# A change to a kernel

A Trainium2 kernel in raw Bass. Each change is traced through the code before it is run; then its result is given, and at the end why.

## The inputs

From the reference program:

~~~python
kernel_name = 'mk_flamingo_gated_d1_seqx_r2_4460f4'
~~~

The reference program's inputs, by name, type and shape:

~~~text
x: float32 [4, 1024, 512]
ctx_1024: float32 [4, 1024, 512]
g_xattn: float32 [1]
g_ffn: float32 [1]
L0_ffn_w_gate: float32 [1536, 512]
L0_ffn_w_up: float32 [1536, 512]
L0_ffn_w_down: float32 [512, 1536]
~~~

## The kernel

This version passes the check below. Parts that the changes do not touch are left out, as marked.

~~~python
from contextlib import ExitStack
import concourse.bass as bass
import numpy as np
from concourse import mybir
ALU = mybir.AluOpType
ACT = mybir.ActivationFunctionType
AX = mybir.AxisListType
F32 = mybir.dt.float32
F16 = mybir.dt.float16
I16 = mybir.dt.int16
U16 = mybir.dt.uint16
B, T, H, NH, HD, I = 4, 1024, 512, 16, 32, 1536
# ... lines 13 to 20 left out
QPOW, KPOW = 2.0 ** -5, 2.0 ** -6
NQ = B * NH // 4
# ... lines 23 to 71 left out
            put(u + 7 + k, "wload", m, 12 + k)
            put(u + 9 + k, "wround", m, k)
            put(u + 9 + k, "wscaled", m, k)
            put(u + 10 + k, "wturn", m, k)
            put(u + 11 + k, "wstore", m, k)
    return jobs
NORM_TILES = {10: (0, 1), 12: (2, 3, 4), 14: (5, 6), 15: (7,)}
class Step:
    def __init__(self, g):
        self.g = g
        self.hf, self.s = hf, s = g // 8, g % 8
        self.p, self.qc = p, qc = hf // 2, hf % 2
        w = 8 * qc + s
        self.inside = 0 <= hf < NHALF
        m = g + 8 + LEAD
        self.hm, self.im = m // 8, m % 8
        self.maxima = 0 <= self.hm < NHALF
        self.out = hf - 1 if s == (3 if hf == NHALF else 4) and 1 <= hf <= NHALF else None
        self.turn = None
        if w == 8 and 0 <= p and p + 2 < NQ:
# ... lines 92 to 98 stand in the diff
        if 0 <= p and p + 2 < NQ and w in (0, 2, 6, 8, 10, 14):
            k = (0, 2, 6, 8, 10, 14).index(w)
            self.rope = (p + 2, k // 3, k % 3)
        elif -10 <= g <= -5:
            self.rope = (1, (g + 10) // 3, (g + 10) % 3)
        self.add = hf - 1 if s == 5 and 1 <= hf < NHALF else None
        self.norm = []
        if 2 <= p + 3 < NQ:
            self.norm += [(p + 3, i) for i in NORM_TILES.get(w, ())]
        if g < -7:
            self.norm += [(1, 2 * (g + 11)), (1, 2 * (g + 11) + 1)] if g < -8 else [(1, 6), (1, 7)]
        self.norm.sort()
        self.load_context = p + 2 if w == 1 and 1 <= p and p + 2 < NQ else None
        self.load_columns = p + 3 if w == 6 and 0 <= p and p + 3 < NQ else None
        self.store_parts = None
        if w == 9 and 0 <= p and p + 2 < NQ:
# ... lines 115 to 121 stand in the diff
        self.store = p - 1 if w == 7 and 1 <= p <= NQ else None
        last, inside = hf == NHALF - 1, self.inside and hf < NHALF - 1
        self.sum = (hf, s // 2) if last and s % 2 == 1 else (hf, {1: 0, 4: 2, 7: 1}[s]) if inside and s % 3 == 1 else None
        self.accumulate = (hf, s // 6, s - 1) if inside and s in (3, 6) else None
        self.dens = None
        if s == 6 and inside:
            self.dens = (hf, 0)
        elif s in (1, 2) and 1 <= hf < NHALF:
            self.dens = (hf - 1, s)
        elif last and s in (3, 5, 7):
            self.dens = (hf, s // 2 - 1)
        elif hf == NHALF and s == 1:
            self.dens = (hf - 1, 3)
        self.num_out = hf - 1 if s == 1 and 1 <= hf <= NHALF else None
        self.den_out = hf - 1 if s == (2 if hf == NHALF else 3) and 1 <= hf <= NHALF else None
        self.stats = None
        if w >= 14 and 0 <= p < NQ:
            self.stats = (p, 0, w - 14)
        elif w == 0 and 1 <= p <= NQ:
            self.stats = (p - 1, 0, 2)
        elif p == NQ and 5 <= w < 8:
            self.stats = (p - 1, 1, w - 5)
        elif 6 <= w < 9 and 1 <= p < NQ:
# ... lines 145 to 147 left out
def all_steps():
# ... lines 149 to 152 left out
    for i, st in enumerate(steps):
        if 8 * st.qc + st.s == 8 and 1 <= st.p <= NQ and st.p % 4 == 0:
# ... lines 155 to 164 left out
    found = [("x", n) for n in range(8)]
    for u in range(48):
        if x_tile(u) is not None:
            found.append(("x", x_tile(u)))
        found += [j for j in TILE_JOBS.get(u, []) if j[0] == "wturn"]
    return found
BESIDE = turned_beside_gate()
BESIDE_NO = {job: n for n, job in enumerate(BESIDE)}
def unit_uses():
    uses = [("turn", 0, 1), ("turn", 0, 0)]
    for st in STEPS:
        if st.maxima:
            uses += [("max", st.hm, 2 * st.im), ("max", st.hm, 2 * st.im + 1)]
        if st.out is not None:
            uses.append(("out", st.out))
        if st.turn is not None:
            uses.append(("turn", *st.turn))
        uses += [j for j in st.side if j[0] == "wturn"]
    return uses
UNIT_USES = unit_uses()
# ... lines 185 to 190 stand in the diff
    return 16 * hm + u + 1
def den_no(hf, n):
    return 3 * hf + n + 1
def sum_no(hf, n):
    return 3 * hf + (1, 3, 2)[n]
def rope_no(p, w):
    return 1 if p == 0 else 2 * p + w
def w_no(m, k):
    return 12 * m + k + 1
def wsc_no(m, n):
    return n if m == 0 else 4 + 6 * (m - 1) + n
ALL = 9
ALL_NO = {n: ALL * (k + 1) for k, n in enumerate(("w0", "x_row", "w1", "w2", "g_row", "h_row", "u_row", "o_row"))}
R1, R2 = 9, 9
class Arena:
    def __init__(self, nc):
        self.nc, self.at, self.end = nc, (nc.sbuf_base + 63) // 64 * 64, nc.sbuf_usable_end // 64 * 64
    def __call__(self, name, shape, dt):
        size = int(np.prod(shape[1:])) * {F32: 4, F16: 2, I16: 2, U16: 2}[dt]
        t = self.nc.alloc_sbuf_tensor_at(name, shape, dt, offset=self.at)
# ... lines 211 to 213 left out
class Kernel:
    def __init__(self, nc, ctx, x, ctx_in, gx, gf, wg, wu, wd, cos_d, sin_d, id_d, bias_d, out):
# ... lines 216 to 224 left out
        self.bias_s = nc.dram_tensor("bias_scratch", (4 * NH, T), F16).ap()
        self.part_d = [[nc.dram_tensor(f"part{i}{j}_scratch", shape, F16).ap() for j, shape in enumerate(((2, 2, 128, 512), (2, 1, 128, T)))]
# ... lines 227 to 229 left out
        self.wt_d = [[nc.dram_tensor(f"wt{m}{j}_scratch", (128, OT, H), F16).ap() for j in range(2)] for m in range(3)]
# ... lines 231 to 236 left out
        self.tg = A("tg", [128, 2], F32)
        self.half = A("half", [128, 8], F32)
# ... lines 239 to 248 left out
        self.turned = A("turned", [32, 128], F32)
# ... lines 250 to 264 left out
        self.QA = [A(f"QA{i}", [128, 2, 4, 512], F16) for i in range(2)]
        self.KA = [A(f"KA{i}", [128, 4, T], F16) for i in range(2)]
        self.Pb = [A(f"P{i}", [128, 4, 512], F32) for i in range(NP)]
        at = A.at - 2 * 8192
        self.bias = nc.alloc_sbuf_tensor_at("bias", [32, T], F32, offset=at)
# ... lines 270 to 288 left out
        A.at = x_and_w
# ... lines 290 to 297 left out
        self.hi = [A(f"hi{i}", [128, T], F16) for i in range(2)]
        self.lo = [A(f"lo{i}", [128, T], F16) for i in range(2)]
        gq_at = A.end - 2 * OT * N
        self.gq = nc.alloc_sbuf_tensor_at("gq", [128, OT, N], I16, offset=gq_at)
        A.at = early
        self.Wg = [A(f"Wg{i}", [128, OT, H], F16) for i in range(2)]
        self.xf = [A(f"xf{i}", [128, H], F32) for i in range(NXF)]
        A.at = start
# ... lines 306 to 317 left out
        A.at = gt_at
        self.Wd = [A(f"Wd{i}", [128, OT, H], F16) for i in range(2)]
        assert A.at <= gq_at
        A.at = start
        self.uf = [A(f"uf{i}", [128, GW], F32) for i in range(NUF)]
        self.uq = [A(f"uq{i}", [128, GW], I16) for i in range(NUQ)]
        self.oh = [A(f"oh{i}", [128, OT, 512], F16) for i in range(2)]
        self.ol = [A(f"ol{i}", [128, OT, 512], F16) for i in range(2)]
        self.oq = [A(f"oq{i}", [128, 512], I16) for i in range(2)]
        self.xr2 = [A(f"xr2{i}", [128, H], F32) for i in range(NXR)]
        assert A.at <= gt_at
        A.at = x2s_at
        self.wl.append(A("wl3", [128, 512], F32))
        self.prt = [self.ol[0][:, 4 * i:4 * i + 4, :].rearrange("p a n -> p (a n)").bitcast(F32) for i in range(2)]
        self.pab = [self.ol[1][:, 2 * i:2 * i + 2, :].rearrange("p a n -> p (a n)").bitcast(I16) for i in range(2)]
        def sem(name):
            return ctx.enter_context(nc.semaphore(name))
        self.d_id, self.d_g, self.d_cs, self.d_bias = sem("d_id"), sem("d_g"), sem("d_cs"), sem("d_bias")
        self.d_cg = [sem(f"d_cg{i}") for i in range(3)]
        self.d_xg = [sem(f"d_xg{i}") for i in range(4)]
# ... lines 338 to 343 stand in the diff
        self.d_wl = [sem(f"d_wl{i}") for i in range(NWL)]
        self.d_wh = [[sem(f"d_wh{i}{j}") for j in range(2)] for i in range(2)]
        self.d_Wg, self.d_Wd = sem("d_Wg"), sem("d_Wd")
        self.d_Wu = [sem(f"d_Wu{i}") for i in range(2)]
        self.d_xf = [sem(f"d_xf{i}") for i in range(NXF)]
        self.d_ev = [sem(f"d_ev{i}") for i in range(NEV)]
        self.d_gt = [sem(f"d_gt{i}") for i in range(NGT)]
        self.d_uf = [sem(f"d_uf{i}") for i in range(NUF)]
        self.d_xr = [sem(f"d_xr{i}") for i in range(NXR)]
        self.d_out = [sem(f"d_out{i}") for i in range(NXR)]
        self.pe_turn, self.pe_max = sem("pe_turn"), sem("pe_max")
        self.pe_score, self.pe_pv, self.pe_den = sem("pe_score"), sem("pe_pv"), sem("pe_den")
        self.pe_tden, self.pe_tnum, self.pe_wturn = sem("pe_tden"), sem("pe_tnum"), sem("pe_wturn")
        self.pe_tx, self.pe_prj, self.pe_down = sem("pe_tx"), sem("pe_prj"), sem("pe_down")
        self.a_tg, self.a_bias = sem("a_tg"), sem("a_bias")
        self.a_xn, self.a_hi, self.a_exp = sem("a_xn"), sem("a_hi"), sem("a_exp")
        self.a_num, self.a_den, self.a_wh = sem("a_num"), sem("a_den"), sem("a_wh")
        self.a_wn, self.a_wi = sem("a_wn"), sem("a_wi")
        self.a_xhi, self.a_ev, self.a_gq = sem("a_xhi"), sem("a_ev"), sem("a_gq")
        self.a_sig, self.a_gab, self.a_uabs = sem("a_sig"), sem("a_gab"), sem("a_uabs")
        self.a_pab, self.a_uq, self.a_oh = sem("a_pab"), sem("a_uq"), sem("a_oh")
        self.v_aux, self.v_bias, self.v_st1, self.v_mv1 = sem("v_aux"), sem("v_bias"), sem("v_st1"), sem("v_mv1")
        self.v_rope0, self.v_lo, self.v_max, self.v_cm, self.v_row = sem("v_rope0"), sem("v_lo"), sem("v_max"), sem("v_cm"), sem("v_row")
        self.v_rec, self.v_x2, self.v_x2b = sem("v_rec"), sem("v_x2"), sem("v_x2b")
        self.v_sum, self.v_st2, self.v_mv2, self.v_ymax = sem("v_sum"), sem("v_st2"), sem("v_mv2"), sem("v_ymax")
        self.v_wmax, self.v_wsc, self.v_wmul, self.v_wrnd = sem("v_wmax"), sem("v_wsc"), sem("v_wmul"), sem("v_wrnd")
        self.v_wl, self.v_xc, self.v_xq, self.v_xlo = sem("v_wl"), sem("v_xc"), sem("v_xq"), sem("v_xlo")
        self.v_mx, self.v_sgq, self.v_gab, self.v_gmax = sem("v_mx"), sem("v_sgq"), sem("v_gab"), sem("v_gmax")
# ... lines 372 to 378 stand in the diff
    def bank(self, use, half):
        return self.quad[UNIT[use] % 2][:, 512 * half:512 * half + 512]
    def bank_release(self, use, half):
        n = UNIT[use] - 2
        while n >= 0:
            kind, *a = UNIT_USES[n]
            if kind == "max":
                return self.v_max, max_no(*a)
            if kind == "out":
                return (self.v_x2 if half else self.v_rec), a[0] + 1
            if kind == "turn":
                return self.v_lo, turn_no(*a, half)
            if half == 0:
                return self.v_wl, w_no(*a)
            n -= 2
        return None
    def beside_bank(self, job):
        z = BESIDE_NO[job] % 2
        return self.quad[3][:, 512 * z:512 * z + 512]
    def beside_release(self, job):
# ... lines 399 to 416 left out
QS = {n: k for k, n in enumerate(
# ... lines 418 to 424 left out
Q_NO = {n: k + 1 for k, n in enumerate(Q_OPS)}
# ... lines 426 to 437 left out
    return sum(GAB_ON_ACT[i] == GAB_ON_ACT[n] for i in range(n + 1))
def pab_no(n):
    return sum(PAB_ON_ACT[i] == PAB_ON_ACT[n] for i in range(n + 1))
def g2_tail():
    return range(48 - LATE, 52 - LATE), {n: 52 - LATE + n // 2 for n in range(48) if n % 2 == 1 and 52 - LATE + n // 2 < 48}
TODO = [(ch, ot) for ch in range(NCH) for ot in range(OT)]
def sync_program(e, K):
    def load_context(p):
        b, c = columns(p)
        if p >= 3:
            e.wait_ge(K.pe_pv, 16 * (p - 3) + 16)
        e.dma_start(K.cg[p % 3][:, :, :], K.cr[b, :, :, c]).then_inc(K.d_cg[p % 3], 16)
    def load_x_columns(p):
        b, c = columns(p)
        if p >= 4:
            e.wait_ge(K.g_x2, 2 * (p - 4) + 2)
        e.dma_start(K.xg[p % 4][:, :, :], K.xr[b, :, :, c]).then_inc(K.d_xg[p % 4], 16)
    def load_rows(n):
        if n >= NXL:
            e.wait_ge(K.v_st1, n - NXL + 1)
# ... lines 458 to 465 stand in the diff
        e.wait_ge(K.v_lo, turn_no(p, w, 1))
        e.dma_start(dst[1], K.lo[w][:, :].rearrange("r (c t) -> r c t", c=n)).then_inc(K.d_part[w], 16)
# ... lines 468 to 476 stand in the diff
            else:
# ... lines 478 to 487 stand in the diff
        row = K.QA[p % 2][100:101, qc, :, :].rearrange("o h (n q) -> o (h n) q", q=128)
        e.dma_start(row, K.crow[k][0:16, :]).then_inc(K.d_crow[k], 16)
    def load_weight(m, k):
        z, use, old = K.w_buffer(m, k)
        if (m, k) == (0, 0):
            e.wait_ge(K.v_st1, NT)
        if (m, k) == (1, 3):
            e.wait_ge(K.v_st2, 12 * NQ)
        if old is not None:
            m0, k0 = old
            if k0 < 12:
                e.wait_ge(K.v_wmax, w_no(m0, k0))
            else:
                e.wait_ge(K.g_wq, w_no(m0, k0 - 12))
        e.dma_start(K.wl[z][:, :], K.w_tile(m, k % 12)).then_inc(K.d_wl[z], 16)
    def store_weight(m, n):
        for i in range(2):
            if m < 2:
                dst, src = K.wt_d[m][i][:, n, :], K.wh[n % 2][i][:, :]
            else:
                ct, pc = n // 3, n % 3
                dst = K.wt_d[m][i][:, 4 * pc:4 * pc + 4, 128 * ct:128 * ct + 128]
                src = K.wh[n % 2][i][:, :].rearrange("p (a n) -> p a n", a=4)
# ... lines 511 to 514 left out
            e.dma_start(dst, src).then_inc(K.d_wh[n % 2][i], 16)
    def load_x(n):
        if n >= NXF:
            e.wait_ge(K.pe_tx, n - NXF + 1)
        if n % 8 == 0:
            e.wait_ge(K.d_x2s, 64 * (n // 8) + 64)
        e.dma_start(K.xf[n % NXF][:, :], K.x2_d[128 * n:128 * n + 128, :]).then_inc(K.d_xf[n % NXF], 16)
    e.dma_start(K.ident[:, :], K.id_d).then_inc(K.d_id, 16)
    e.dma_start(K.gg[:, 0:1], K.gx.rearrange("(a n) -> a n", a=1).to_broadcast([128, 1])).then_inc(K.d_g, 16)
    e.dma_start(K.gg[:, 1:2], K.gf.rearrange("(a n) -> a n", a=1).to_broadcast([128, 1])).then_inc(K.d_g, 16)
    load_context(0)
    e.dma_start(K.bias[:, :], K.bias_d).then_inc(K.d_bias, 16)
    e.dma_start(K.cos[:, :, :], K.cos_d).then_inc(K.d_cs, 16)
    e.dma_start(K.sin[:, :, :], K.sin_d).then_inc(K.d_cs, 16)
    for n in range(4):
        load_rows(n)
    load_x_columns(0)
    for n in range(4, 8):
        load_rows(n)
    load_context(1)
    load_x_columns(1)
    e.wait_ge(K.a_bias, 1)
# ... lines 537 to 546 stand in the diff
        if st.load_context is not None:
            load_context(st.load_context)
        if st.store_parts is not None:
            store_parts(*st.store_parts)
        if st.stack is not None:
            load_stack(*st.stack)
        if st.load_columns is not None:
            load_x_columns(st.load_columns)
        if st.rows is not None:
            write_rows(st.rows)
        if st.store is not None:
            p = st.store
            b, c = columns(p)
            if p == NQ - 1:
                e.wait_ge(K.v_x2b, 1)
            else:
                e.wait_ge(K.g_x2, 2 * p + 2)
            e.dma_start(K.x2r[b, :, :, c], K.x2s[:, :, :]).then_inc(K.d_x2s, 16)
        if st.ffn_loads:
            for h in range(2):
                for i in range(2):
                    e.wait_ge(K.d_wh[h][i], 16 * 6)
            e.wait_ge(K.d_st[1], 112 * 8)
# ... lines 570 to 679 left out
            e.wait_ge(K.v_out, m + 1)
            e.dma_start(K.out_rows[128 * m:128 * m + 128, :], K.xr2[m % NXR][:, :]).then_inc(K.d_out[m % NXR], 16)
    for k in range(NXR):
        e.wait_ge(K.d_out[k], 16 * len(range(k, NT, NXR)))
def tensor_program(e, K):
    ident = K.ident[:, :]
    def turn(p, w):
        use = ("turn", p, w)
        for half in range(2):
            if K.bank_release(use, half):
                e.wait_ge(*K.bank_release(use, half))
            if half == 0:
                if (p, w) == (0, 0):
                    e.wait_ge(K.v_rope0, 4)
                else:
                    e.wait_ge(K.g_rope, rope_no(p, w))
            for i in range(4):
                mm = e.transpose(K.bank(use, half)[:, 128 * i:128 * i + 128], K.t1[w][:, 4 * half + i, :], ident)
            mm.then_inc(K.pe_turn, 1)
    def row_max(hm, u, c):
# ... lines 700 to 707 stand in the diff
                      start=True, stop=True)
        if c == 1:
            mm.then_inc(K.pe_max, 1)
    def score(hf, kt, h):
        p, qc = hf // 2, hf % 2
        n = score_no(hf, kt, h)
        if n > 2:
            e.wait_ge(K.a_exp, n - 2)
        if kt == 0 and h == 0:
            e.wait_ge(K.d_crow[hf % 2], 16 * (hf // 2) + 16)
        e.matmul(K.score[h % 2], K.KA[p % 2][0:101, h, 128 * kt:128 * kt + 128],
                 K.QA[p % 2][0:101, qc, h, :], start=True, stop=True).then_inc(K.pe_score, 1)
    def turn_weight(m, n, ps):
        e.wait_ge(K.g_wq, w_no(m, n))
        for i in range(4):
            mm = e.transpose(ps[:, 128 * i:128 * i + 128], K.wq[n % NWQ][:, 128 * i:128 * i + 128], ident)
        mm.then_inc(K.pe_wturn, 1)
# ... lines 725 to 731 stand in the diff
            score(st.hf, st.s, 0)
            score(st.hf, st.s, 1)
        if st.maxima:
            row_max(st.hm, 2 * st.im, 0)
            row_max(st.hm, 2 * st.im, 1)
            row_max(st.hm, 2 * st.im + 1, 0)
        if st.inside:
            score(st.hf, st.s, 2)
        if st.maxima:
            row_max(st.hm, 2 * st.im + 1, 1)
        if st.inside:
            score(st.hf, st.s, 3)
        if before is not None and before.inside:
            hf, kt, p = before.hf, before.s, before.p
            if kt == 0 and hf > 0:
                e.wait_ge(K.a_num, hf)
            e.wait_ge(K.a_exp, score_no(hf, kt, 3))
            for h in range(4):
                mm = e.matmul(K.num[32 * h:32 * h + 32, :], K.cg[p % 3][:, kt, 32 * h:32 * h + 32],
                              K.Pb[before.g % NP][:, h, :], start=kt == 0, stop=kt == 7)
            mm.then_inc(K.pe_pv, 1)
        if st.out is not None:
            hf = st.out
            for half, src, sem, done in ((0, K.denT, K.a_den, K.pe_tden), (1, K.numT, K.a_num, K.pe_tnum)):
                ps = K.bank(("out", hf), half)
                e.wait_ge(*K.bank_release(("out", hf), half))
                e.wait_ge(sem, hf + 1)
                for i in range(4):
                    mm = e.transpose(ps[:, 128 * i:128 * i + 128], src[:, 128 * i:128 * i + 128], ident)
# ... lines 761 to 781 left out
        before = st
# ... lines 783 to 793 left out
    def project(k, W, wslot, cp, nq, between):
        z = k % nq
        for h in range(2):
# ... lines 797 to 805 left out
            for n, (w_, x_, c) in enumerate(terms):
# ... lines 807 to 838 left out
            m = 0
            for ot in range(OT):
                if i == 0:
                    e.wait_ge(K.v_ol, OT * ch + ot + 1)
                for o, r in ((K.oh, 0), (K.ol, 0), (K.oh, 1)):
                    mm = e.matmul(ps, o[k][:, ot, sl], K.Wd[r][:, ot, :], start=m == 0, stop=m == 3 * OT - 1)
                    m += 1
            mm.then_inc(K.pe_down, 1)
def scalar_program(e, K):
    def normalize(p, first, last):
        b = p // 4
        for i in range(first, last):
            n = 8 * b + i
            if i == 0:
                e.wait_ge(K.d_xg[p % 4], 16 * (p // 4) + 16)
                e.wait_ge(K.g_r1, R1 * b + R1)
                if p == 1:
                    e.wait_ge(K.v_rope0, 3)
                elif p > 1:
                    e.wait_ge(K.g_ropes, p - 1)
# ... lines 859 to 866 stand in the diff
        n = 8 * hf + kt
        e.wait_ge(K.pe_score, score_no(hf, kt, h))
        if h == 0 and n >= NP:
            m = n - NP
            e.wait_ge(K.pe_pv, m + 1)
            hm, km = m // 8, m % 8
            if hm < NHALF - 1 and km % 3 < 2:
                e.wait_ge(K.g_sum, 3 * hm + km // 3 + 1)
            elif hm < NHALF - 1:
                e.wait_ge(K.d_acc[km // 3], 16 * hm + 16)
            else:
                e.wait_ge(K.v_sum, m // 2 - 4 * (NHALF - 1) + 1)
        e.activation(K.Pb[pb][:, h, :], K.score[h % 2], ACT.Exp, scale=SCALE / (QPOW * KPOW)).then_inc(K.a_exp, 1)
    def high_weight(m, n, ps):
        e.wait_ge(K.pe_wturn, w_no(m, n))
        if 6 * m + n // 2 > 0:
            e.wait_ge(K.d_wh[n % 2][0], 16 * (6 * m + n // 2))
        e.activation(K.wh[n % 2][0][:, :], ps, ACT.Copy).then_inc(K.a_wh, 1)
    e.wait_ge(K.d_g, 32)
# ... lines 886 to 895 stand in the diff
            exponent(st.hf, st.s, 1)
        if st.num_out is not None:
            hf = st.num_out
            e.wait_ge(K.pe_pv, 8 * hf + 8)
            if hf == 0:
                e.wait_ge(K.a_tg, 1)
            else:
                e.wait_ge(K.pe_tnum, hf)
            e.activation(K.numT[:, :], K.num, ACT.Copy, scale=K.tg[:, 0:1]).then_inc(K.a_num, 1)
        if st.den_out is not None:
            hf = st.den_out
            e.wait_ge(K.pe_den, den_no(hf, 3 if hf == NHALF - 1 else 2))
            if hf > 0:
                e.wait_ge(K.pe_tden, hf)
            e.activation(K.denT[:, :], K.den, ACT.Copy).then_inc(K.a_den, 1)
        if st.inside:
            exponent(st.hf, st.s, 2)
            exponent(st.hf, st.s, 3)
        if st.turn is not None:
            turned(*st.turn, 0)
            turned(*st.turn, 1)
        for job in st.side:
            if job[0] == "wturn":
                high_weight(*job[1:], K.bank(job, 0))
            if job[0] == "wround":
# ... lines 921 to 924 left out
                e.activation(K.wi[:, :], K.wl[k % 3][:, :], ACT.Copy).then_inc(K.a_wi, 1)
            if job[0] == "wrounded":
                m, k = job[1:]
                e.wait_ge(K.a_wi, 2 * k + 1)
                e.activation(K.wl[k % 3][:, :], K.wi[:, :], ACT.Copy).then_inc(K.a_wi, 1)
            if job[0] == "wnorm_1":
                e.wait_ge(K.v_all, ALL_NO["w0"])
                e.activation(K.wmx[:, 2:3], K.wmx[:, 1:2], ACT.Copy, scale=1.0 / 256.0).then_inc(K.a_wn, 1)
            if job[0] == "wnorm_3":
                e.wait_ge(K.v_wsc, 4)
                e.activation(K.wsc[:, :], K.wsc[:, :], ACT.Copy, scale=K.wmx[:, 3:4]).then_inc(K.a_wn, 1)
        for p, i in st.norm:
            normalize(p, i, i + 1)
    def high_x(n):
        e.wait_ge(K.pe_tx, n + 1)
        src = K.beside_bank(("x", n)).rearrange("p (a n) -> p a n", a=4)
        e.activation(K.x_hi[:, :, 128 * n:128 * n + 128], src, ACT.Copy, bias=-MAGIC).then_inc(K.a_xhi, 1)
    def evict(k, nq):
# ... lines 943 to 946 left out
        e.activation(K.ev[k % NEV][:, :], K.quad[k % nq][:, :], ACT.Copy).then_inc(K.a_ev, 1)
# ... lines 948 to 964 left out
    def sigmoid(n, i):
# ... lines 966 to 969 left out
        e.activation(K.sgm[n % NSG][:, :], view(n), ACT.Sigmoid, scale=sg).then_inc(K.a_sig, 1)
    e.wait_ge(K.v_q, Q_NO["g_r"])
    for ot in range(OT):
        for cp in range(4):
            evict(48 + 4 * ot + cp, 4)
            for n in GATE_PLAN[4 * ot + cp]:
                if n < 48:
                    e.wait_ge(K.d_gt[n % NGT], 16 * (n // NGT) + 16)
                    e.activation(view(n), K.gt[n % NGT][:, :], ACT.Copy, scale=rg).then_inc(K.a_gq, 1)
# ... lines 979 to 991 left out
    for n in range(48):
# ... lines 993 to 995 left out
        e.activation(K.uq[n % NUQ][:, :], K.uf[uf_uses % NUF][:, :], ACT.Abs, scale=ru).then_inc(K.a_uabs, 1)
# ... lines 997 to 1004 left out
    def quantize_up(n):
# ... lines 1006 to 1011 left out
        e.activation(K.uq[n % NUQ][:, 0:512], K.uf[u % NUF][:, 0:512], ACT.Copy, scale=ru).then_inc(K.a_uq, 1)
    def high_o(n):
# ... lines 1014 to 1017 left out
        e.activation(K.oh[ch % 2][:, ot, :], K.oq[n % 2][:, :], ACT.Copy).then_inc(K.a_oh, 1)
# ... lines 1019 to 1023 left out
def vector_program(e, K):
    def row_stats(m):
        e.wait_ge(K.d_xl[m % NXL], 16 * (m // NXL) + 16)
        e.bn_stats(K.st1[m % 2][:, :], K.xl[m % NXL][:, :]).then_inc(K.v_st1, 1)
        e.wait_ge(K.v_st1, m + 1)
        e.bn_aggr(K.mv1[:, m, :], K.st1[m % 2][:, :]).then_inc(K.v_mv1, 1)
    def row_max(hm, u):
        cm = K.cm[hm % 2]
        e.wait_ge(K.pe_max, max_no(hm, u))
        if u == 0:
            if hm < 2:
                e.wait_ge(K.v_cm, hm + 1)
            else:
                e.wait_ge(K.v_row, 4 * hm - 4)
        e.tensor_reduce(cm[:, u:u + 1], K.quad[UNIT["max", hm, u] % 2][:, :], AX.X, ALU.max).then_inc(K.v_max, 1)
    def turn_rows(hm):
        e.wait_ge(K.v_max, max_no(hm, 15))
        if hm >= 2:
            e.wait_ge(K.d_crow[hm % 2], 16 * (hm // 2))
        for i in range(4):
            e.transpose(K.crow[hm % 2][:, 32 * i:32 * i + 32], K.cm[hm % 2][32 * i:32 * i + 32, :]).then_inc(K.v_row, 1)
# ... lines 1045 to 1052 stand in the diff
        if n % 8 == 0:
# ... lines 1054 to 1067 stand in the diff
    cb = K.cos[:, :, :].unsqueeze(2).to_broadcast([128, 8, 4, HD])
    sb = K.sin[:, :, :].unsqueeze(2).to_broadcast([128, 8, 4, HD])
    e.wait_ge(K.d_cs, 32)
    e.wait_ge(K.a_xn, 8)
    e.tensor_tensor(o1, v, cb, ALU.mult).then_inc(K.v_rope0, 1)
    e.wait_ge(K.g_rope, 1)
    e.tensor_tensor(o2[:, :, :, 0:16], v[:, :, :, 16:32], sb[:, :, :, 0:16], ALU.mult).then_inc(K.v_rope0, 1)
# ... lines 1075 to 1083 stand in the diff
        e.wait_ge(K.v_all, n + 1)
        for i in range(4):
            e.transpose(K.turned[:, 32 * i:32 * i + 32], K.spread[32 * i:32 * i + 32, :]).then_inc(K.v_all, 1)
        e.wait_ge(K.v_all, n + 5)
        for i in range(4):
            e.tensor_reduce(out[32 * i:32 * i + 32, :], K.turned[:, :], AX.X, ALU.max).then_inc(K.v_all, 1)
    def weight_now(job):
        what, m = job[:2]
        wm = K.wmx
        if what == "wmax":
            k = job[2]
            z, use, _ = K.w_buffer(m, k)
            e.wait_ge(K.d_wl[z], 16 * use + 16)
            if k == 0 and m > 0:
                e.wait_ge(K.g_wq, 12 * m)
            e.tensor_reduce(K.wsc[:, 16 * k:16 * k + 16], K.wl[z][:, :].rearrange("p (b e) -> p b e", e=32), AX.X, ALU.max,
                            apply_absolute_value=True).then_inc(K.v_wmax, 1)
        elif what == "wscale" and m > 0:
            e.wait_ge(K.v_wmax, 12 * m + 12)
            e.tensor_scalar(K.wsc[:, :], K.wsc[:, :], 1.0 / 7.0, 1e-12, ALU.mult, ALU.max).then_inc(K.v_wsc, 1)
# ... lines 1104 to 1106 left out
        elif what == "wscale_r":
# ... lines 1108 to 1112 left out
        elif what == "wall":
            e.wait_ge(K.v_wsc, wsc_no(m, 3))
            everywhere(wm[:, 4 * m + 1:4 * m + 2], wm[:, 4 * m:4 * m + 1], f"w{m}")
        elif what == "wnorm_2":
            e.wait_ge(K.a_wn, 1)
            e.reciprocal(wm[:, 3:4], wm[:, 2:3]).then_inc(K.v_wsc, 1)
        elif what == "wnorm":
# ... lines 1120 to 1131 left out
    def round_weight(m, k):
        z, use, _ = K.w_buffer(m, 12 + k)
        blk = K.wl[z][:, :].rearrange("p (b e) -> p b e", e=32)
        rb = K.wrc[:, 16 * k:16 * k + 16].unsqueeze(2).to_broadcast([128, 16, 32])
# ... lines 1136 to 1149 left out
    for st in STEPS:
        if st.maxima:
            row_max(st.hm, 2 * st.im)
            row_max(st.hm, 2 * st.im + 1)
        if st.out is not None:
            hf = st.out
            p, qc = hf // 2, hf % 2
            y = K.x2s[:, 4 * qc:4 * qc + 4, :]
# ... lines 1158 to 1165 left out
            if p > 0 and qc == 0:
                e.wait_ge(K.d_x2s, 16 * p)
            e.tensor_tensor(y.rearrange("p i (h d) -> p i h d", d=HD), num, K.rdn[:, :, :].unsqueeze(3).to_broadcast([128, 4, 4, HD]),
                            ALU.mult).then_inc(K.v_x2, 1)
            if hf == NHALF - 1:
                e.wait_ge(K.v_x2, hf + 1)
                e.tensor_tensor(y, y, K.xg[p % 4][:, 4 * qc:4 * qc + 4, :], ALU.add).then_inc(K.v_x2b, 1)
        if st.turn is not None:
            low_part(*st.turn, 0)
            low_part(*st.turn, 1)
# ... lines 1176 to 1178 left out
        if st.rows is not None:
            turn_rows(st.rows)
# ... lines 1181 to 1185 left out
        for job in st.side:
            if job[0] == "stat":
                row_stats(job[1])
            elif job[0] in ("wmax", "wscale_r", "wall", "wnorm_2"):
# ... lines 1190 to 1195 left out
        if st.stats is not None:
            p, qc, part = st.stats
            g, c = p % 4, slice(4 * qc, 4 * qc + 4)
            if part == 0:
                if (p, qc) == (NQ - 1, 1):
                    e.wait_ge(K.v_x2b, 1)
                else:
                    e.wait_ge(K.g_x2, 2 * p + qc + 1)
                for i in range(4 * qc, 4 * qc + 4):
# ... lines 1205 to 1210 left out
    def global_max(src, name):
        k = 2 * ("x_row", "g_row", "h_row", "u_row", "o_row").index(name)
        e.tensor_reduce(K.red[:, k:k + 1], src, AX.X, ALU.max).then_inc(K.v_q, 1)
# ... lines 1214 to 1241 left out
    def low_x(n):
        src = K.beside_bank(("x", n)).rearrange("p (a n) -> p a n", a=4)
        c = slice(128 * n, 128 * n + 128)
        e.wait_ge(K.a_xhi, n + 1)
        e.scalar_tensor_tensor(K.x_lo[:, :, c], src, MAGIC, K.x_hi[:, :, c], ALU.subtract, ALU.subtract).then_inc(K.v_xlo, 1)
# ... lines 1247 to 1259 left out
    for cp in range(4):
        for ot in range(OT):
# ... lines 1262 to 1272 left out
            for job in TILE_JOBS.get(12 * cp + ot, []):
                if job[0] == "wturn":
                    low_weight(*job[1:], K.beside_bank(job))
                elif job[0] == "wround":
# ... lines 1277 to 1295 left out
    for ot in range(OT):
        for cp in range(4):
            largest(48 + 4 * ot + cp, 4 * ot + cp)
            for n in GATE_PLAN[4 * ot + cp]:
                if n < 48:
# ... lines 1301 to 1308 left out
                    e.tensor_tensor_reduce(out=K.sgm[k][:, :], in0=K.gab[z][:, :], in1=K.sgq[k][:, :], scale=1.0, scalar=0.0, op0=ALU.mult,
# ... lines 1310 to 1324 left out
    for n in range(48):
# ... lines 1326 to 1337 left out
        e.tensor_tensor_reduce(out=K.prt[z], in0=K.uq[n % NUQ][:, :], in1=K.pab[z], scale=1.0, scalar=0.0, op0=ALU.mult,
# ... lines 1339 to 1345 left out
    e.tensor_scalar(sc["fin"], sc["so"], K.wmx[:, 10:11], K.tg[:, 1:2], ALU.mult, ALU.mult).then_inc(K.v_q, 1)
# ... lines 1347 to 1378 left out
def gpsimd_program(e, K):
    cb = K.cos[:, :, :].unsqueeze(2).to_broadcast([128, 8, 4, HD])
    sb = K.sin[:, :, :].unsqueeze(2).to_broadcast([128, 8, 4, HD])
    def rope(p, w, part):
        src = K.cg[p % 3] if w else K.xn
        v = src[:, :, :].rearrange("p i (h d) -> p i h d", d=HD)
# ... lines 1385 to 1396 left out
        elif part == 1:
            if (p, w) == (1, 0):
                e.wait_ge(K.v_rope0, 4)
            elif p > 0:
                e.wait_ge(K.g_rope, rope_no(p, w) - 1)
            e.tensor_tensor(o2[:, :, :, 0:16], v[:, :, :, 16:32], sb[:, :, :, 0:16], ALU.mult)
            mm = e.tensor_tensor(o2[:, :, :, 16:32], v[:, :, :, 0:16], sb[:, :, :, 16:32], ALU.mult)
            if w == 0:
                mm.then_inc(K.g_ropes, 1)
            else:
                mm.then_inc(K.g_ropek, 1)
        else:
            if w == 0:
                e.wait_ge(K.g_ropes, p)
            else:
                e.wait_ge(K.g_ropek, p + 1)
            e.tensor_tensor(K.t1[w][:, :, :], K.t1[w][:, :, :], K.t2[:, :, :], ALU.add).then_inc(K.g_rope, 1)
    e.memset(K.half[:, :], -0.5).then_inc(K.g_half, 1)
    e.memset(K.eps[:, :], 1e-5).then_inc(K.g_half, 1)
    e.memset(K.one_half[:, :], 1.5).then_inc(K.g_half, 1)
    e.memset(K.minus[:, :], -1.0).then_inc(K.g_half, 1)
    e.memset(K.seventh[:, :], 1.0 / 7.0).then_inc(K.g_half, 1)
    e.memset(K.ones[:, :], 1.0).then_inc(K.g_ones, 1)
    for part in range(3):
        rope(0, 1, part)
    def step_of(out, a, b, op, sem, count):
        if count > 1:
            e.wait_ge(sem, count - 1)
        e.tensor_tensor(out, a, b, op).then_inc(sem, 1)
    def deviation(nw, var, rs, sem, base):
        step_of(nw[0][:, :], var, K.eps[:, :], ALU.add, sem, base + 1)
        step_of(nw[1][:, :], nw[0][:, :], K.half[:, :], ALU.pow, sem, base + 2)
        step_of(nw[2][:, :], nw[1][:, :], nw[1][:, :], ALU.mult, sem, base + 3)
        step_of(nw[3][:, :], nw[2][:, :], nw[0][:, :], ALU.mult, sem, base + 4)
        step_of(nw[2][:, :], nw[3][:, :], K.half[:, :], ALU.mult, sem, base + 5)
        step_of(nw[3][:, :], nw[2][:, :], K.one_half[:, :], ALU.add, sem, base + 6)
        step_of(rs, nw[1][:, :], nw[3][:, :], ALU.mult, sem, base + 7)
    def deviation_1(b):
        c = slice(8 * b, 8 * b + 8)
        if b == 0:
            e.wait_ge(K.g_half, 5)
        e.wait_ge(K.v_mv1, 8 * b + 8)
        deviation(K.nwt, K.mv1[:, c, 1], K.rs1[:, c], K.g_r1, R1 * b)
        step_of(K.nwt[0][:, :], K.mv1[:, c, 0], K.rs1[:, c], ALU.mult, K.g_r1, R1 * b + 8)
        step_of(K.nm1[:, c], K.nwt[0][:, :], K.minus[:, :], ALU.mult, K.g_r1, R1 * b + 9)
    def deviation_2(b):
# ... lines 1443 to 1448 left out
    def weight(job):
        if job[0] == "wscale" and job[1] == 0:
            e.wait_ge(K.v_wmax, 12)
            e.memset(K.wpair[:, :, 1], 1e-12).then_inc(K.g_wsc, 1)
            e.tensor_tensor(K.wpair[:, :, 0], K.wsc[:, :], K.seventh[:, :].to_broadcast([128, 192]), ALU.mult).then_inc(K.g_wsc, 1)
        elif job[0] == "wdivide":
            m, k = job[1:]
            z, use, _ = K.w_buffer(0, 12 + k)
            blk = K.wl[z][:, :].rearrange("p (b e) -> p b e", e=32)
            e.wait_ge(K.d_wl[z], 16 * use + 16)
            if k == 0:
                e.wait_ge(K.v_wsc, 3)
            e.tensor_tensor(blk, blk, K.wrc[:, 16 * k:16 * k + 16].unsqueeze(2).to_broadcast([128, 16, 32]), ALU.mult).then_inc(K.g_wdiv, 1)
        elif job[0] == "wscaled":
            m, k = job[1:]
            blk = K.wl[K.w_buffer(m, 12 + k)[0]][:, :].rearrange("p (b e) -> p b e", e=32)
            scale = K.wsc[:, 16 * k:16 * k + 16].unsqueeze(2).to_broadcast([128, 16, 32])
            if m == 0:
                e.wait_ge(K.a_wi, 2 * k + 2)
                if k == 0:
                    e.wait_ge(K.a_wn, 2)
            else:
                e.wait_ge(K.v_wrnd, w_no(m - 1, k))
                if k == 0:
                    e.wait_ge(K.v_wsc, wsc_no(m, 6))
            if w_no(m, k) > NWQ:
                e.wait_ge(K.pe_wturn, w_no(m, k) - NWQ)
            e.tensor_tensor(K.wq[k % NWQ][:, :].rearrange("p (b e) -> p b e", e=32), blk, scale, ALU.mult).then_inc(K.g_wq, 1)
    deviation_1(0)
    for st in STEPS:
        if st.rope is not None:
            rope(*st.rope)
        if st.add is not None:
            hf = st.add
            p, qc = hf // 2, hf % 2
            y = K.x2s[:, 4 * qc:4 * qc + 4, :]
            e.wait_ge(K.v_x2, hf + 1)
            e.tensor_tensor(y, y, K.xg[p % 4][:, 4 * qc:4 * qc + 4, :], ALU.add).then_inc(K.g_x2, 1)
        if st.deviation is not None:
            deviation_2(st.deviation)
        for job in st.side:
            if job[0] == "deviation":
                deviation_1(job[1])
            else:
                weight(job)
        if st.sum is not None and st.hf < NHALF - 1:
            hf, n = st.sum
            e.wait_ge(K.a_exp, score_no(hf, st.s, 3))
            if hf > 0:
                e.wait_ge(K.pe_den, den_no(hf - 1, n))
            e.tensor_tensor(K.Ps[n][:, :, :], K.Pb[(st.g - 1) % NP][:, :, :], K.Pb[st.g % NP][:, :, :], ALU.add).then_inc(K.g_sum, 1)
        if st.accumulate is not None:
# ... lines 1501 to 1510 left out
        K = Kernel(nc, ctx, x, ctx_in, gx, gf, wg, wu, wd, cos_d, sin_d, id_d, bias_d, out)
# ... lines 1512 to 1528 left out
def constants():
# ... lines 1530 to 1535 left out
    slope = 2.0 ** (-8.0 * np.arange(1, NH + 1) / NH)
# ... lines 1537 to 1542 left out
def kernel(**inputs):
# ... lines 1544 to 1550 left out
    for name, a in {**given, **constants()}.items():
        arrays[f"in_{name}_dram"] = a
        args.append(nc.dram_tensor(f"in_{name}_dram", a.shape, _mybir.dt.from_np(a.dtype), kind="ExternalInput").ap())
# ... lines 1554 to 1557 left out
~~~

## The check

Each version is built for the chip and then run in the instruction-level simulator with its race detector on. The run must end, and the outputs must be finite and agree with the reference within bounds. A version can fail by a data race, a semaphore race, a deadlock, NaN or inf, wrong values, a read of memory that it has not written, or a refusal by the build. The simulator fills memory that was never written with NaN and refuses most reads of bytes that still belong to an earlier tile.

## Change 1, to the kernel above

~~~diff
--- before.py
+++ after.py
@@ -92,7 +92,7 @@
             self.turn = (p + 2, 0)
         elif w == 0 and 0 <= p and p + 1 < NQ:
             self.turn = (p + 1, 1)
-        elif g == -3:
+        elif g == -7:
             self.turn = (1, 0)
         self.side = []
         self.rope = None
@@ -115,7 +115,7 @@
             self.store_parts = (p + 2, 0)
         elif w == 1 and 0 <= p and p + 1 < NQ:
             self.store_parts = (p + 1, 1)
-        elif g == -2:
+        elif g == -6:
             self.store_parts = (1, 0)
         self.stack = (p + 1, w - 1) if 0 <= p and 1 <= w <= 2 and p + 1 < NQ else None
         self.rows = self.hm if 0 <= self.hm < NHALF and self.im == 7 else None
@@ -185,6 +185,8 @@
 UNIT = {use: n for n, use in enumerate(UNIT_USES)}
 def turn_no(p, w, half):
     return 4 * p + 2 * (w if p else 1 - w) + half + 1
+def stack_no(p):
+    return 112 * (p // 2 + p % 2)
 def score_no(hf, kt, h):
     return 32 * hf + 4 * kt + h + 1
 def max_no(hm, u):
@@ -338,6 +340,7 @@
         self.d_xl = [sem(f"d_xl{i}") for i in range(NXL)]
         self.d_part = [sem(f"d_part{i}") for i in range(2)]
         self.d_st = [sem(f"d_st{i}") for i in range(2)]
+        self.d_first_k, self.d_first_q = sem("d_first_k"), [sem(f"d_first_q{i}") for i in range(4)]
         self.d_crow = [sem(f"d_crow{i}") for i in range(2)]
         self.d_x2s = sem("d_x2s")
         self.d_acc = [sem(f"d_acc{i}") for i in range(2)]
@@ -372,7 +375,7 @@
         self.v_g2, self.v_q, self.v_pab, self.v_pmax = sem("v_g2"), sem("v_q"), sem("v_pab"), sem("v_pmax")
         self.v_oq, self.v_ol, self.v_out, self.v_all = sem("v_oq"), sem("v_ol"), sem("v_out"), sem("v_all")
         self.g_half, self.g_ones, self.g_rope, self.g_ropes = sem("g_half"), sem("g_ones"), sem("g_rope"), sem("g_ropes")
-        self.g_ropek = sem("g_ropek")
+        self.g_ropek, self.a_aux = sem("g_ropek"), sem("a_aux")
         self.g_sum, self.g_x2, self.g_r1, self.g_r2 = sem("g_sum"), sem("g_x2"), sem("g_r1"), sem("g_r2")
         self.g_wq = sem("g_wq")
         self.g_wsc, self.g_wdiv = sem("g_wsc"), sem("g_wdiv")
@@ -458,8 +461,8 @@
         e.dma_start(K.xl[n % NXL][:, :], K.x_rows[128 * n:128 * n + 128, :]).then_inc(K.d_xl[n % NXL], 16)
     def store_parts(p, w):
         e.wait_ge(K.a_hi, turn_no(p, w, 1))
-        if p >= 2:
-            e.wait_ge(K.d_st[p % 2], 112 * (p // 2))
+        if p >= 3:
+            e.wait_ge(K.d_st[p % 2], stack_no(p - 2))
         dst = [K.part_d[p % 2][w][n].rearrange("c r t -> r c t") for n in range(2)]
         n = (2, 1)[w]
         e.dma_start(dst[0], K.hi[w][:, :].rearrange("r (c t) -> r c t", c=n)).then_inc(K.d_part[w], 16)
@@ -468,9 +471,9 @@
     def load_stack(p, w):
         if p >= 2:
             e.wait_ge(K.pe_score, score_no(2 * (p - 2) + 1, 7, 3))
-        e.wait_ge(K.d_part[w], 32 * p + 32)
-        if p == 0 and w == 0:
-            e.wait_ge(K.v_aux, 4)
+        e.wait_ge(K.d_part[w], 32 * p)
+        if p == 1 and w == 0:
+            e.wait_ge(K.v_aux, 2)
         for n, part in enumerate(((0, 0, 1), (0, 1, 0))[w]):
             if w == 0:
                 rows = K.QA[p % 2][32 * n:32 * n + 32, :, :, :].rearrange("d c h t -> d (c h) t")
@@ -478,10 +481,23 @@
                 rows = K.KA[p % 2][32 * n:32 * n + 32, :, :]
             e.dma_start(rows, K.part_d[p % 2][w][part].rearrange("c (h d) t -> d (c h) t", d=32)).then_inc(K.d_st[p % 2], 16)
         if w == 0:
-            if p == 0:
-                e.wait_ge(K.d_bias, 48)
             bias = K.bias_s.rearrange("(n h) t -> n h t", h=NH)[:, 4 * (p % 4):4 * (p % 4) + 4, :]
             e.dma_start(K.KA[p % 2][96:100, :, :], bias).then_inc(K.d_st[p % 2], 16)
+    def first_keys():
+        e.wait_ge(K.v_lo, 2)
+        for h in range(4):
+            for n, src in enumerate((K.hi[1], K.lo[1], K.hi[1])):
+                e.dma_start(K.KA[0][32 * n:32 * n + 32, h, :], src[32 * h:32 * h + 32, :]).then_inc(K.d_first_k, 16)
+        e.wait_ge(K.a_aux, 2)
+        e.wait_ge(K.d_bias, 48)
+        bias = K.bias_s.rearrange("(n h) t -> n h t", h=NH)[:, 0:4, :]
+        e.dma_start(K.KA[0][96:100, :, :], bias).then_inc(K.d_first_k, 16)
+    def first_queries():
+        e.wait_ge(K.v_lo, 4)
+        for h in range(4):
+            for n, src in enumerate((K.hi[0], K.hi[0], K.lo[0])):
+                dst = K.QA[0][32 * n:32 * n + 32, :, h, :]
+                e.dma_start(dst, src[32 * h:32 * h + 32, :].rearrange("d (c t) -> d c t", c=2)).then_inc(K.d_first_q[h], 16)
     def write_rows(hf):
         p, qc, k = hf // 2, hf % 2, hf % 2
         e.wait_ge(K.v_row, 4 * hf + 4)
@@ -537,10 +553,8 @@
     e.dma_start(K.bias_s[0:32, :], K.biash[0][:, :]).then_inc(K.d_bias, 16)
     e.wait_ge(K.v_bias, 1)
     e.dma_start(K.bias_s[32:64, :], K.biash[1][:, :]).then_inc(K.d_bias, 16)
-    store_parts(0, 1)
-    store_parts(0, 0)
-    load_stack(0, 1)
-    load_stack(0, 0)
+    first_keys()
+    first_queries()
     load_context(2)
     load_x_columns(2)
     for st in STEPS:
@@ -700,8 +714,12 @@
         p, qc, h, qt = hm // 2, hm % 2, u // 4, u % 4
         q0 = 128 * qt
         use = ("max", hm, u)
-        if qc == 0 and u == 0 and c == 0:
-            e.wait_ge(K.d_st[p % 2], 112 * (p // 2) + 112)
+        if hm == 0 and u % 4 == 0 and c == 0:
+            if u == 0:
+                e.wait_ge(K.d_first_k, 208)
+            e.wait_ge(K.d_first_q[u // 4], 48)
+        elif p > 0 and qc == 0 and u == 0 and c == 0:
+            e.wait_ge(K.d_st[p % 2], stack_no(p))
         if c == 0 or K.bank_release(use, 1) != K.bank_release(use, 0):
             e.wait_ge(*K.bank_release(use, c))
         mm = e.matmul(K.bank(use, c), K.QA[p % 2][0:100, qc, h, q0:q0 + 128], K.KA[p % 2][0:100, h, 512 * c:512 * c + 512],
@@ -725,7 +743,7 @@
     e.wait_ge(K.d_id, 16)
     for w in (1, 0):
         turn(0, w)
-    e.wait_ge(K.v_aux, 4)
+    e.wait_ge(K.a_aux, 2)
     before = None
     for st in STEPS:
         if st.inside:
@@ -859,8 +877,14 @@
             e.activation(K.xn[:, i, :], K.xg[p % 4][:, i, :], ACT.Identity, scale=K.rs1[:, n:n + 1], bias=K.nm1[:, n:n + 1]).then_inc(K.a_xn, 1)
     def turned(p, w, half):
         e.wait_ge(K.pe_turn, turn_no(p, w, half))
-        if p > 0 and half == 0:
-            e.wait_ge(K.d_part[w], 32 * p)
+        if p == 1 and half == 0:
+            if w:
+                e.wait_ge(K.d_first_k, 208)
+            else:
+                for h in range(4):
+                    e.wait_ge(K.d_first_q[h], 48)
+        elif p > 1 and half == 0:
+            e.wait_ge(K.d_part[w], 32 * p - 32)
         e.activation(K.hi[w][:, 512 * half:512 * half + 512], K.bank(("turn", p, w), half), ACT.Copy, scale=(QPOW, KPOW)[w]).then_inc(K.a_hi, 1)
     def exponent(hf, kt, h):
         pb = (8 * hf + kt) % NP
@@ -886,10 +910,15 @@
     e.activation(K.tg[:, :], K.gg[:, :], ACT.Tanh).then_inc(K.a_tg, 1)
     e.wait_ge(K.d_bias, 16)
     e.activation(K.biash[0][:, :], K.bias[:, :], ACT.Copy).then_inc(K.a_bias, 1)
+    e.wait_ge(K.a_tg, 1)
+    for rows, value in ((K.KA[0][96:128, :, :], -1.0), (K.QA[0][96:128, :, :, :].rearrange("p c h t -> p (c h) t"), QPOW * KPOW)):
+        some = K.tg[96:128, 0:1].to_broadcast([32, rows.shape[1] * rows.shape[2]]).rearrange("p (a t) -> p a t", a=rows.shape[1])
+        e.activation(rows, some, ACT.Copy, scale=0.0, bias=value).then_inc(K.a_aux, 1)
+    turned(0, 1, 0)
+    turned(0, 1, 1)
     normalize(0, 0, 8)
-    for w in (1, 0):
-        for half in range(2):
-            turned(0, w, half)
+    turned(0, 0, 0)
+    turned(0, 0, 1)
     for st in STEPS:
         if st.inside:
             exponent(st.hf, st.s, 0)
@@ -1045,8 +1074,14 @@
     def low_part(p, w, half):
         c = slice(512 * half, 512 * half + 512)
         e.wait_ge(K.a_hi, turn_no(p, w, half))
-        if p > 0 and half == 0:
-            e.wait_ge(K.d_part[w], 32 * p)
+        if p == 1 and half == 0:
+            if w:
+                e.wait_ge(K.d_first_k, 208)
+            else:
+                for h in range(4):
+                    e.wait_ge(K.d_first_q[h], 48)
+        elif p > 1 and half == 0:
+            e.wait_ge(K.d_part[w], 32 * p - 32)
         e.scalar_tensor_tensor(K.lo[w][:, c], K.bank(("turn", p, w), half), (QPOW, KPOW)[w], K.hi[w][:, c], ALU.mult, ALU.subtract).then_inc(K.v_lo, 1)
     def centre_x(n):
         e.wait_ge(K.d_xf[n % NXF], 16 * (n // NXF) + 16)
@@ -1054,14 +1089,14 @@
             e.wait_ge(K.g_r2, R2 * (n // 8) + R2)
         e.tensor_scalar(K.xf[n % NXF][:, :], K.xf[n % NXF][:, :], K.mv2[:, n, 0:1], K.rs2[:, n:n + 1], ALU.subtract, ALU.mult).then_inc(K.v_xc, 1)
     for i in range(2):
-        e.memset(K.KA[i][96:128, :, :], -1.0).then_inc(K.v_aux, 1)
-        e.memset(K.QA[i][96:128, :, :, :], QPOW * KPOW).then_inc(K.v_aux, 1)
-    for i in range(2):
         e.memset(K.cm[i][:, :], 0.0).then_inc(K.v_cm, 1)
     for n in range(8):
         row_stats(n)
     e.wait_ge(K.a_bias, 1)
     e.tensor_tensor(K.biash[1][:, :], K.bias[:, :], K.biash[0][:, :], ALU.subtract).then_inc(K.v_bias, 1)
+    low_part(0, 1, 0)
+    low_part(0, 1, 1)
+    e.memset(K.KA[1][96:128, :, :], -1.0).then_inc(K.v_aux, 1)
     v = K.xn[:, :, :].rearrange("p i (h d) -> p i h d", d=HD)
     o1 = K.t1[0][:, :, :].rearrange("p i (h d) -> p i h d", d=HD)
     o2 = K.t2[:, :, :].rearrange("p i (h d) -> p i h d", d=HD)
@@ -1075,9 +1110,9 @@
     e.tensor_tensor(o2[:, :, :, 16:32], v[:, :, :, 0:16], sb[:, :, :, 16:32], ALU.mult).then_inc(K.v_rope0, 1)
     e.wait_ge(K.v_rope0, 3)
     e.tensor_tensor(K.t1[0][:, :, :], K.t1[0][:, :, :], K.t2[:, :, :], ALU.add).then_inc(K.v_rope0, 1)
-    for w in (1, 0):
-        for half in range(2):
-            low_part(0, w, half)
+    low_part(0, 0, 0)
+    low_part(0, 0, 1)
+    e.memset(K.QA[1][96:128, :, :, :], QPOW * KPOW).then_inc(K.v_aux, 1)
     def everywhere(out, column, name):
         n = ALL_NO[name] - ALL
         e.tensor_reduce(K.spread[:, :], column.to_broadcast([128, 32]).unsqueeze(2), AX.X, ALU.max).then_inc(K.v_all, 1)
~~~

### Trace

1. Hunks in order.
 - Step: turn (1,0) moves from g=-3 to g=-7, and its store from g=-2 to g=-6. This touches UNIT, quads 0/1, hi[0] and lo[0].
 - `stack_no(p)` is new. Semaphores d_first_k, d_first_q[4] and a_aux are new.
 - store_parts and load_stack: new counts on d_st, d_part and v_aux.
 - first_keys and first_queries: SBUF-to-SBUF DMAs into KA[0] and QA[0], replacing part_d for p=0.
 - PE: row_max waits on the new semaphores, and the start wait becomes a_aux 2.
 - ACT: turned has new release waits, two constant fills are added, and turned(0,1) moves ahead of normalize(0).
 - DVE: low_part has new waits, the KA[0]/QA[0] memsets are gone, the KA[1]/QA[1] memsets move, and low_part(0,1) moves ahead of the query rope.

2. Counts on d_st. Pair p=0 no longer adds. load_stack(p,0) issues 3+1 DMAs and load_stack(p,1) issues 3, so each pair adds 112. On d_st[1]: p=1 gives 112, p=3 gives 224, p=15 gives 896. `112 * (p // 2 + p % 2)` gives 112, 224 and 112*8=896. On d_st[0]: p=2 gives 112 and p=4 gives 224, and the formula gives 112 and 224. The printed FFN wait `e.wait_ge(K.d_st[1], 112 * 8)` still matches eight odd pairs. store_parts(3) waits d_st[1] ≥ stack_no(1)=112, so part_d[1] has been read. store_parts(2) meets an untouched part_d[0], so skipping its wait is right. Lines 570 to 679 are left out, so a d_st[0] wait there cannot be checked.

3. Counts on d_part. Two stores per pair from p=1 make 32*p after pair p. load_stack waits 32*p, so for p=1 both stores have landed. turned(2,·) and low_part(2,·) wait 32*2-32=32, the stores of pair 1. For p=15 they wait 448, the stores of pairs 1 to 14. Could pair p+1 fill the count early? Its stores need a_hi of p+1, which ACT gates on the full count of p. Closed.

4. New transfers, sizes and contents. Keys: n=0,1,2 takes hi, lo, hi; the old part list for w=1 was (0,1,0), the same. Queries: hi, hi, lo against (0,0,1). Source rows 32h..32h+31 land on partitions 32n..32n+31 of head h, as `(h d) t -> d (c h) t` did. The query source splits 1024 into c=2 by t=512 and QA[0][rows,:,h,:] is 32×2×512, so shapes agree. d_first_k gets 12+1 DMAs = 208, and each d_first_q[h] gets 48. Both match the waits.

5. Sources of those reads. first_keys waits `K.v_lo, 2`. turn_no(0,1,half) is 1 and 2, and turn_no(0,0,half) is 3 and 4. DVE issues low_part(0,1,0), (0,1,1), then (0,0,0), (0,0,1), so the numbers agree, and each waits a_hi first, so hi is covered too. first_queries waits v_lo 4. The bias read keeps `K.d_bias, 48`.

6. Who writes partitions 96 to 127 now? KA[0] and QA[0]: ACT, before turned(0,1). Operands: `K.tg[96:128, 0:1]` broadcast to [32,4096], split as 4×1024 for KA and 8×512 for QA. Out is fp16 SBUF, 32 partitions from 96, immediates 0.0 and -1.0 or 2^-11; Copy with an immediate bias appears elsewhere (`bias=-MAGIC`). The ACT page of the Trainium skill gives func(scale*in+bias), so a finite tanh times 0 plus the constant yields the old memset value. tg is finite and read after `e.wait_ge(K.a_tg, 1)`.

7. Can the bias DMA or row 100 be overwritten by these fills? first_keys waits a_aux 2 before writing KA[0][96:100]. write_rows(0) comes later on SP, after that same wait. For KA[1] and QA[1], DVE increments v_aux to 1 and 2. load_stack(1,0) runs at w=1, before load_stack(1,1) at w=2, and waits v_aux 2. PE reads KA[1] row 100 only after d_st[1] 112, which hangs from DMAs issued behind that wait. So the dropped v_aux 4 wait on PE loses nothing.

8. PE entry for hm=0: u=0 waits d_first_k 208 and d_first_q[0] 48; u=4, 8, 12 wait heads 1, 2, 3. These equal h = u//4, and all precede score(0). hm=1 follows with QA[0] both halves landed. p=1 uses stack_no(1)=112. load_stack(2) overwrites KA[0] and QA[0] only after score_no(1,7,3), as before.

9. Prologue cycle? ACT turned(0,1,0) waits pe_turn 1; PE turn(0,1) has no bank release (UNIT 0, n=-2) and waits g_rope 1; GpSimd's rope(0,1) precedes deviation_1(0), its printed waits being on itself (lines 1385 to 1396 are left out). DVE finishes row_stats(0..7) and v_bias before low_part(0,1), so g_r1 9 can come. ACT then normalizes, DVE's `K.a_xn, 8` is met, v_rope0 reaches 4, PE does turn(0,0). No edge returns. The two readers of quad 0 are ordered per bank by a_hi, and PE's turn(0,0) writes quad 1.

10. Steps around g=-7. norm for p=1 runs at g=-11 to -8, rope(1,0) at -10 to -8 and turn(1,0) at -7 waits rope_no(1,0)=2, produced at g=-8 by GpSimd. ACT's normalizations precede its turned at -7. Does turned(1,0) block on something later? It waits d_first_q, issued before SP's loop, dependent on v_lo 4 from the prologue. DVE low_part(1,0) waits a_hi 5 and 6. The following max units wait v_lo 5 and 6 through UNIT, recomputed from STEPS in the same order. SP's store at g=-6 needs a_hi 6 and v_lo 6, both from step -7. No cycle appears.

11. Reuse of hi/lo. hi[0], lo[0] at (1,0) wait all four d_first_q; hi[1], lo[1] at (1,1), g=0, wait d_first_k 208; (2,0) at g=8 waits d_part[0] 32. Each last reader has finished. Is writing hi[1] before normalize an alias hazard? Lines 290 to 297 are left out; nothing printed shows an earlier tenant.

12. Forecast: no fault is met. The riskiest new access is the KA[0][96:100] bias DMA over ACT's fill, closed by `e.wait_ge(K.a_aux, 2)`; next comes the early overwrite of hi[0], closed by the four `K.d_first_q[h], 48` waits. What remains is a wait in left-out lines that still expects the old d_st or d_part totals. The version is expected to pass.

Verdict before the run: it passes the check (chance of passing: 85 in 100).

### Result

The version passed the check. It also gave the right result on a Trainium2 chip.

## Why change 1 passed

A near version failed with a data race:

~~~text
RaceCondition: Serialization hazard (Pool instruction with Q7 core 6 writing SBUF partitions 96-111 then Pool instruction with Q7 core 0 writing SBUF partitions 96-111): the earlier instruction is Pool instruction #10 and engine Pool is only synchronized with Pool instructions through #4 when the current instruction issues; two Q7 cores both reading, or both writing, the same 16 SBUF partitions at the same time can corrupt data and hang the Pool engine (seen on trn2 hardware). Make the Pool engine wait for the earlier instruction's completion before it issues the current one.
Earlier instruction:
[cut]
~~~

From that version to this one (the hunks that bear on the fault; 2 others are left out):

~~~diff
--- before.py
+++ after.py
@@ -474,5 +474,5 @@
         e.wait_ge(K.d_part[w], 32 * p)
         if p == 1 and w == 0:
-            e.wait_ge(K.g_aux, 4)
+            e.wait_ge(K.v_aux, 2)
         for n, part in enumerate(((0, 0, 1), (0, 1, 0))[w]):
             if w == 0:
@@ -489,5 +489,5 @@
             for n, src in enumerate((K.hi[1], K.lo[1], K.hi[1])):
                 e.dma_start(K.KA[0][32 * n:32 * n + 32, h, :], src[32 * h:32 * h + 32, :]).then_inc(K.d_first_k, 16)
-        e.wait_ge(K.g_aux, 2)
+        e.wait_ge(K.a_aux, 2)
         e.wait_ge(K.d_bias, 48)
         bias = K.bias_s.rearrange("(n h) t -> n h t", h=NH)[:, 0:4, :]
@@ -744,5 +744,5 @@
     for w in (1, 0):
         turn(0, w)
-    e.wait_ge(K.g_aux, 2)
+    e.wait_ge(K.a_aux, 2)
     before = None
     for st in STEPS:
@@ -911,4 +911,8 @@
     e.wait_ge(K.d_bias, 16)
     e.activation(K.biash[0][:, :], K.bias[:, :], ACT.Copy).then_inc(K.a_bias, 1)
+    e.wait_ge(K.a_tg, 1)
+    for rows, value in ((K.KA[0][96:128, :, :], -1.0), (K.QA[0][96:128, :, :, :].rearrange("p c h t -> p (c h) t"), QPOW * KPOW)):
+        some = K.tg[96:128, 0:1].to_broadcast([32, rows.shape[1] * rows.shape[2]]).rearrange("p (a t) -> p a t", a=rows.shape[1])
+        e.activation(rows, some, ACT.Copy, scale=0.0, bias=value).then_inc(K.a_aux, 1)
     turned(0, 1, 0)
     turned(0, 1, 1)
@@ -1093,4 +1097,5 @@
     low_part(0, 1, 0)
     low_part(0, 1, 1)
+    e.memset(K.KA[1][96:128, :, :], -1.0).then_inc(K.v_aux, 1)
     v = K.xn[:, :, :].rearrange("p i (h d) -> p i h d", d=HD)
     o1 = K.t1[0][:, :, :].rearrange("p i (h d) -> p i h d", d=HD)
@@ -1108,4 +1113,5 @@
     low_part(0, 0, 0)
     low_part(0, 0, 1)
+    e.memset(K.QA[1][96:128, :, :, :], QPOW * KPOW).then_inc(K.v_aux, 1)
     def everywhere(out, column, name):
         n = ALL_NO[name] - ALL
@@ -1447,8 +1453,4 @@
     e.memset(K.seventh[:, :], 1.0 / 7.0).then_inc(K.g_half, 1)
     e.memset(K.ones[:, :], 1.0).then_inc(K.g_ones, 1)
-    def constant_rows(i):
-        e.memset(K.KA[i][96:128, :, :], -1.0).then_inc(K.g_aux, 1)
-        e.memset(K.QA[i][96:128, :, :, :], QPOW * KPOW).then_inc(K.g_aux, 1)
-    constant_rows(0)
     for part in range(3):
         rope(0, 1, part)
@@ -1509,5 +1511,4 @@
             e.tensor_tensor(K.wq[k % NWQ][:, :].rearrange("p (b e) -> p b e", e=32), blk, scale, ALU.mult).then_inc(K.g_wq, 1)
     deviation_1(0)
-    constant_rows(1)
     for st in STEPS:
         if st.rope is not None:
~~~

The fault of the near version lies in the constant rows 96 to 127 of KA and QA. It filled them on Pool: `constant_rows(0)` followed `e.memset(K.ones[:, :], 1.0)` with no wait.

Pool's cores are counted from the operand's start partition. In a memset from partition 0, core 6 writes 96-111; in one starting at 96, core 0 does. The message gives the rule: Pool must wait for the earlier instruction before another core writes the same 16 partitions. Program order does not do this; the skill's GPSIMD page likewise says consecutive Pool instructions are no barrier between cores.

Six memsets precede `constant_rows(0)`, which fits #5 to #10 with Pool synchronized through #4. So the pair is likely the `K.ones` memset and the first fill of KA[0]; the message, as cut, does not name it.

Here ACT fills KA[0] and QA[0] with `e.activation(rows, some, ACT.Copy, scale=0.0, bias=value)`, and DVE fills KA[1] and QA[1]. No printed Pool memset starts at 96. The order against later users is kept by `e.wait_ge(K.a_aux, 2)` before the bias DMA and at PE's start, and by `e.wait_ge(K.v_aux, 2)` before the stack of pair 1.

The trace in hindsight. The forecast was right. Steps 6 and 7 decided it: they find the fills on ACT and DVE and close them against the bias DMA, `write_rows` and PE. The recounts agree: 13*16=208, 3*16=48, 7*16=112, 896 for eight odd pairs, and 448 for pair 15.

However, no step asked why the fills avoid Pool, so the near version's hazard went unnamed.

Steps 2, 9 and 11 leaned on left-out lines (570 to 679, 1385 to 1396, 290 to 297). Step 8's "all precede score(0)" also needs LEAD, which is not printed. The passing run settles these doubts for the simulator, and the correct chip result agrees.

To carry over. When a constant fill of a partition slice such as 96 to 127 changes engine, check whether it lands on Pool beside full-height instructions with no wait between, since its cores count from the operand's start partition; then recheck the semaphore that each later user waits on.
